# A change to a kernel

A Trainium2 kernel in raw Bass. Each change is traced through the code before it is run; then its result is given, and at the end why.

## The inputs

From the reference program:

~~~python
kernel_name = 'mk_sandwich_d2_jaxref_r8_1ccd9b'
~~~

The reference program's inputs, by name, type and shape:

~~~text
L0_attn_x: float32 [1, 1024, 256]
L0_attn_Wq: float32 [256, 256]
L0_attn_bq: float32 [256]
L0_attn_Bq: float32 [16, 256]
L0_attn_Aq: float32 [256, 16]
L0_attn_Wk: float32 [256, 256]
L0_attn_bk: float32 [256]
L0_attn_Bk: float32 [16, 256]
L0_attn_Ak: float32 [256, 16]
L0_attn_Wv: float32 [256, 256]
L0_attn_bv: float32 [256]
L0_attn_Bv: float32 [16, 256]
L0_attn_Av: float32 [256, 16]
L0_attn_Wo: float32 [256, 256]
L0_attn_bo: float32 [256]
L0_attn_Bo: float32 [16, 256]
L0_attn_Ao: float32 [256, 16]
L0_ffn_Wg: float32 [2, 256, 8]
L0_ffn_bg: float32 [2, 8]
L0_ffn_Wup: float32 [6, 256, 128]
L0_ffn_bup: float32 [6, 128]
L0_ffn_Wsw: float32 [6, 128, 128]
L0_ffn_bsw: float32 [6, 128]
L0_ffn_Wdn: float32 [6, 128, 256]
L0_ffn_bdn: float32 [6, 256]
L0_ffn_Wsu: float32 [256, 256]
L0_ffn_bsu: float32 [256]
L0_ffn_Wsa: float32 [128, 128]
L0_ffn_bsa: float32 [128]
L0_ffn_Wsd: float32 [256, 256]
L0_ffn_bsd: float32 [256]
L1_attn_Wq: float32 [256, 256]
L1_attn_Wk: float32 [256, 64]
L1_attn_Wv: float32 [256, 64]
L1_attn_Wo: float32 [256, 256]
L1_ffn_router_w: float32 [8, 256]
L1_ffn_gate_w: float32 [8, 512, 256]
L1_ffn_up_w: float32 [8, 512, 256]
L1_ffn_down_w: float32 [8, 256, 512]
~~~

## The kernel

This version passes the check below. Parts that the changes do not touch are left out, as marked.

~~~python
from contextlib import ExitStack
import numpy as np
import concourse.bass as bass
from concourse import mybir
F32 = mybir.dt.float32
F32R = mybir.dt.float32r
BF16 = mybir.dt.bfloat16
ALU = mybir.AluOpType
ACT = mybir.ActivationFunctionType
AX = mybir.AxisListType
P = 128
T = 1024
NT = T // P
HALF = 512
D = 256
NC = D // P
HEADS, HD = 16, 16
GROUPS, GH = 4, 4
PARTS = 3
Q_SLOT = [0, 0, 0, 1, 1, 2]
K_SLOT = [0, 1, 2, 0, 1, 0]
SLOTS = len(Q_SLOT)
KS = SLOTS * HD
KM = KS + PARTS
VW = HD + 1
BIG = -3.0e38
EPS = 1e-5
N0 = 8
E0 = 6
ROUNDS = 2
E1 = 8
I1 = 512 // P
# ... lines 33 to 38 stand in the diff
    with ctx:
        ctx.enter_context(nc.sbuf_tensor("arena", [P, ARENA], mybir.dt.uint8))
        build(nc, a, out, ctx)
def build(nc, a, out, ctx):
    K = 1024
    base = nc.sbuf_base - ARENA
    def sb(name, shape, dt, at):
        size = int(np.prod(shape[1:])) * (2 if dt == BF16 else 4)
        assert at % 32 == 0 and at + size <= ARENA, (name, at, size)
        return nc.alloc_sbuf_tensor_at(name, shape, dt, offset=base + at)
    A_, C_, D_, E_, F_, G_, H_, I_, J_ = (0, 24 * K, 56 * K, 80 * K, 96 * K, 105 * K, 129 * K, 177 * K, 189 * K)
    x_res = sb("x_res", [P, NT, D], F32, A_)
    xhi = sb("xhi", [P, NC, T], F32R, A_ + 8 * K)
# ... lines 52 to 57 stand in the diff
    rot = sb("rot", [P, 2, 2, HALF], F32, E_ + 8 * K)
    o_t = sb("o_t", [P, 2, HALF], F32, E_)
    attn = sb("attn", [P, NT, D], F32, E_ + 4 * K)
    vaug = sb("vaug", [P, NT, 288], F32, F_)
    pt = sb("pt", [P, 6, 2, HALF], F32, G_)
    wqkv_hi = sb("wqkv_hi", [P, 3, NC, D], F32R, G_)
    wqkv_lo = sb("wqkv_lo", [P, 3, NC, D], F32R, G_ + 6 * K)
# ... lines 65 to 74 left out
    ident_b = small("ident_b", [P, P], BF16)
# ... lines 76 to 78 left out
    mask_b = small("mask_b", [P, 2, P], BF16)
# ... lines 80 to 89 left out
    mx = small("mx", [P, 2, 16, 2], F32)
# ... lines 91 to 94 left out
    rden = small("rden", [P, 2, 4, GH], F32)
# ... lines 96 to 103 left out
    w_up_hi, w_up_lo = (sb(f"w_up_{i}", [P, N0, NC, P], F32R, H_ + 20 * K * j) for j, i in enumerate(("hi", "lo")))
    w_sw_hi, w_sw_lo = (sb(f"w_sw_{i}", [P, N0, P], F32R, H_ + 8 * K + 20 * K * j) for j, i in enumerate(("hi", "lo")))
    w_dn_hi, w_dn_lo = (sb(f"w_dn_{i}", [P, N0, D], F32R, H_ + 12 * K + 20 * K * j) for j, i in enumerate(("hi", "lo")))
    wg_sb = small("wg_sb", [P, ROUNDS, NC, 8], F32)
    res_t = sb("res_t", [P, NC, T], F32, C_)
    xc_t = sb("xc_t", [P, NC, T], F32, C_ + 8 * K)
    wb0 = sb("wb0", [P, 2, E0, HALF], F32, C_ + 16 * K)
# ... lines 111 to 126 left out
    w1q_hi, w1q_lo = (sb(f"w1q_{i}", [P, 2, NC, D], F32R, G_ + 6784 * j) for j, i in enumerate(("hi", "lo")))
    w1k_hi, w1k_lo = (sb(f"w1k_{i}", [P, 2, NC, P], F32R, G_ + 4096 + 6784 * j) for j, i in enumerate(("hi", "lo")))
    w1v_hi, w1v_lo = (sb(f"w1v_{i}", [P, NC, 64], F32R, G_ + 6144 + 6784 * j) for j, i in enumerate(("hi", "lo")))
    rope = sb("rope", [P, 2, T], F32, G_ + 14 * K)
    w1 = [[sb(f"w1_{n}{b}", [P, 3, 1024], F32R, H_ + 24 * K * b + 12 * K * j) for j, n in enumerate(("hi", "lo"))]
          for b in range(2)]
    raw1 = [stage, sb("stage2", [P, 3072], F32, D_)]
    wb1 = sb("wb1", [P, E1, T], F32, C_)
# ... lines 135 to 150 left out
    PS = ctx.enter_context(nc.psum_tensor("PS", [P, 8, HALF], F32))
    sems = {}
    def sem(name):
        assert name not in sems, name
        sems[name] = ctx.enter_context(nc.semaphore(name))
        return sems[name]
    class Stage:
# ... lines 158 to 173 left out
    scr_q = nc.dram_tensor("scr_q", [2, PARTS, P, T], BF16).ap()
    scr_k = nc.dram_tensor("scr_k", [2, PARTS, P, T], BF16).ap()
# ... lines 176 to 183 left out
    class Start(Stage):
# ... lines 185 to 208 left out
            for m in range(4):
                for c in range(NC):
                    mm = pe.matmul(PS[:, 4 + m, D * c:D * c + D], lora[:, 1, m, P * c:P * c + P], lora[:, 0, m, :],
                                   start=True, stop=True)
                mm.then_inc(s_lora, 1)
        @staticmethod
        def gpsimd(pool):
# ... lines 216 to 221 stand in the diff
        y = sem("norm_done_by_act")
        y_dve = sem("norm_done_by_dve")
        norms = act_tiles = dve_tiles = 0
        def __init__(self, act_tiles):
            self.stat0, self.pool0, self.y0 = 2 * NT * Norm.norms, 2 * POWER_STEPS * Norm.norms, Norm.act_tiles
            self.y0_dve = Norm.dve_tiles
            Norm.norms += 1
            Norm.act_tiles += act_tiles
            Norm.dve_tiles += NT - act_tiles
# ... lines 231 to 252 left out
        def apply_dve(self, dve, hf, src, dst):
            dve.wait_ge(self.step, self.pool0 + POWER_STEPS * hf + 2)
            for t in range(4 * hf, 4 * hf + 4):
                dve.tensor_scalar(dst(t), src(t), mv[:, t, 0:1], rstd[:, t:t + 1], ALU.subtract, ALU.mult)\
                   .then_inc(self.y_dve, 1)
    def norms(tag, work, src=None, wait_src=None, wait_x=None, transposed=True, keep=None,
              split_later=False):
# ... lines 260 to 271 stand in the diff
                    for hf in range(2):
                        wait_src(dve, hf)
                        post.moments(dve, hf, src)
                for hf in range(2):
                    if src:
                        for t in range(4 * hf, 4 * hf + 4):
                            dve.wait_ge(post.y, post.y0 + t + 1)
                            dve.tensor_tensor(x_res[:, t, :], x_res[:, t, :], work[:, t, :], ALU.add).then_inc(s_new, 1)
                        dve.wait_ge(s_new, 4 * hf + 4)
# ... lines 281 to 283 left out
                        pre.moments(dve, hf, lambda t: x_res[:, t, :])
                if transposed:
                    pre.apply_dve(dve, 1, lambda t: x_res[:, t, :], lambda t: work[:, t, :])
                    if not split_later:
                        Norms.split(dve)
            @staticmethod
            def split(dve):
# ... lines 291 to 300 stand in the diff
                    if n:
                        for hf in range(2):
                            n.power(pool, hf)
            @staticmethod
            def tensor(pe):
                if transposed:
                    pe.wait_ge(s_id, 16)
                    for hf in range(2):
                        if hf == 0:
                            pe.wait_ge(pre.y, pre.y0 + 4)
                        else:
                            pe.wait_ge(pre.y_dve, pre.y0_dve + 4)
                        for c in range(NC):
# ... lines 314 to 320 stand in the diff
                    for hf in range(2):
                        post.apply(act, hf, src, lambda t: work[:, t, :])
                if transposed:
                    if wait_x:
                        wait_x(act, 0)
                    pre.apply(act, 0, lambda t: x_res[:, t, :], lambda t: work[:, t, :])
# ... lines 327 to 339 stand in the diff
    def bank_tile(t):
        return PS[:, 4 + t // 2, D * (t % 2):D * (t % 2) + D]
    xn = sb("xn", [P, NT, D], F32, G_ + 12 * K)
    pre0 = norms("pre0", xn, wait_x=lambda eng, hf: eng.wait_ge(s_x[hf], 16), split_later=True)
    s_weff = sem("w_eff")
    s_whi = sem("w_eff_hi")
    s_wlo = sem("w_eff_lo")
    def w0(m, lo):
        if m == 3:
            return wo_lo if lo else wo_hi
        return (wqkv_lo if lo else wqkv_hi)[:, m, :, :]
    class Weights0(Stage):
        @staticmethod
        def vector(dve):
# ... lines 354 to 358 left out
            pre0.split(dve)
            for m in range(4):
                dve.wait_ge(s_whi, m + 1)
                dve.tensor_tensor(w0(m, 1)[:], weff[:, m, :, :], w0(m, 0)[:].bitcast(F32), ALU.subtract)\
                   .then_inc(s_wlo, 1)
        @staticmethod
        def scalar(act):
            for m in range(4):
                act.wait_ge(s_weff, m + 1)
                act.activation(w0(m, 0)[:], weff[:, m, :, :], ACT.Copy).then_inc(s_whi, 1)
    class Constants(Stage):
        @staticmethod
        def gpsimd(pool):
# ... lines 372 to 375 left out
            pool.memset(ka[0][96:99, :, :], 1.0).then_inc(s_cst_b, 1)
            pool.wait_ge(s_cst_b, 3)
            pool.memset(ka[1][96:99, :, :], 1.0).then_inc(s_cst_b, 1)
# ... lines 379 to 381 left out
            pool.tensor_copy(ident_b[:], ident[:]).then_inc(s_cst_b, 1)
            pool.wait_ge(s_cst_b, 5)
            pool.tensor_copy(mask_b[:], mask_raw[:]).then_inc(s_cst_b, 1)
# ... lines 385 to 389 left out
            pool.tensor_tensor(bo_st[32:64, :], bo_b[32:64, :], bo_st[32:64, :].bitcast(F32), ALU.subtract)\
                .then_inc(s_cst_b, 1)
    stages.append(pre0)
# ... lines 393 to 402 left out
    def split_parts(tag, units):
        s_f = sem(tag + "_f32")
        s_p1, s_d, s_p2, s_p3 = (sem(tag + x) for x in ("_part1", "_rest", "_part2", "_part3"))
        class Split:
            f, p1, d, p2, p3 = s_f, s_p1, s_d, s_p2, s_p3
            @staticmethod
            def free(eng, n):
                if n >= 2:
                    eng.wait_ge(s_p1, n - 1)
                    eng.wait_ge(s_d, n - 1)
            @staticmethod
            def act_first(act, n):
                dst, hf = units[n]
                act.wait_ge(s_f, n + 1)
                act.activation(dst[:, 0, HALF * hf:HALF * hf + HALF], qf[:, n % 2, :], ACT.Copy).then_inc(s_p1, 1)
            @staticmethod
            def act_second(act, n):
                dst, hf = units[n]
                act.wait_ge(s_d, n + 1)
                act.activation(dst[:, 1, HALF * hf:HALF * hf + HALF], qd[:, n % 2, :], ACT.Copy).then_inc(s_p2, 1)
# ... lines 423 to 429 left out
            def dve_first(dve, n):
                dst, hf = units[n]
                Split.dve_free(dve, n)
                dve.tensor_tensor(qd[:, n % 2, :], qf[:, n % 2, :], dst[:, 0, HALF * hf:HALF * hf + HALF],
                                  ALU.subtract).then_inc(s_d, 1)
            @staticmethod
            def dve_second(dve, n):
                dst, hf = units[n]
                dve.wait_ge(s_p2, n + 1)
                dve.wait_ge(s_d, n + 1)
                dve.tensor_tensor(dst[:, 2, HALF * hf:HALF * hf + HALF], qd[:, n % 2, :],
                                  dst[:, 1, HALF * hf:HALF * hf + HALF], ALU.subtract).then_inc(s_p3, 1)
# ... lines 442 to 445 left out
    s_v0 = sem("v0_product")
    s_vaug0 = sem("v0_ready")
    s_scr0 = [sem(f"qk0_in_scratch{m}") for m in range(2)]
    def store_parts0(sp, m):
        for op, scr in enumerate((scr_q, scr_k)):
            sp.wait_ge(split0.p3, 4 * m + 2 * op + 2)
            sp.dma_start(scr[m].rearrange("s p t -> p s t"), parts[2 * m + op][:]).then_inc(s_scr0[m], 16)
    class Project0(Stage):
        @staticmethod
# ... lines 455 to 461 stand in the diff
                product(pe, PS[:, 4 + n % 2, :],
                        lambda c: wqkv_hi[:, op, c, P * m:P * m + P], lambda c: wqkv_lo[:, op, c, P * m:P * m + P],
                        lambda c: xhi[:, c, h], lambda c: xlo[:, c, h], NC).then_inc(s_qk0, 1)
            for n in range(NT):
                t = slice(P * n, P * n + P)
                if n >= 4:
                    pe.wait_ge(s_vaug0, n - 3)
                product(pe, PS[:, (6, 7, 2, 3)[n % 4], 0:D], lambda c: xhi[:, c, t], lambda c: xlo[:, c, t],
# ... lines 470 to 481 left out
        def vector(dve):
            for n, (op, m, hf) in enumerate(units0):
                split0.dve_free(dve, n)
                dve.scalar_tensor_tensor(qd[:, n % 2, :], PS[:, 4 + n % 2, :], bqk[:, op, m:m + 1],
                                         parts[2 * m + op][:, 0, HALF * hf:HALF * hf + HALF], ALU.add, ALU.subtract)\
# ... lines 487 to 491 left out
            for n in range(NT):
                dve.wait_ge(s_v0, n + 1)
                dve.tensor_tensor(vaug[:, n, 0:HEADS * VW].rearrange("p (h w) -> p h w", w=VW)[:, :, 0:HD],
                                  PS[:, (6, 7, 2, 3)[n % 4], 0:D].rearrange("p (h w) -> p h w", w=HD),
                                  bv_b[:].rearrange("p (h w) -> p h w", w=HD), ALU.add).then_inc(s_vaug0, 1)
# ... lines 497 to 500 left out
    def attention(tag, causal, s_scr, scr_count, v_ready, kv_heads, store_rest, extra_pool=None):
        units = [(g, qh) for g in range(GROUPS) for qh in range(2)]
        steps, tstart = [], []
        for u, (g, qh) in enumerate(units):
            tstart.append(len(steps))
            for kt in range(4 * (qh + 1) if causal else NT):
                steps.append((u, kt, max(0, P * kt - HALF * qh) if causal else 0))
        tstart.append(len(steps))
        NS = len(steps)
        tiles, send = [], []
        for u, (g, qh) in enumerate(units):
            for hl in range(GH):
                for qt in range(4):
                    keys = P * (4 * qh + qt + 1) if causal else T
                    for kh in range(-(-keys // HALF)):
                        tiles.append((u, hl, qt, kh, min(HALF, keys - HALF * kh)))
            send.append(len(tiles))
        assert len(tiles) == 4 * NS
        n_kh = [1 if causal and qh == 0 else 2 for g, qh in units]
        s_s = sem(tag + "_scores")
        s_max = sem(tag + "_tile_max")
# ... lines 522 to 524 left out
        s_nmT = sem(tag + "_max_transposed")
        s_nmE = sem(tag + "_max_evacuated")
        s_nmR = [sem(f"{tag}_max_rows{i}") for i in range(2)]
        s_T = sem(tag + "_scoresT")
        s_e = sem(tag + "_exp")
        s_pv = sem(tag + "_pv")
        s_oE = sem(tag + "_out_evacuated")
# ... lines 532 to 559 stand in the diff
            attn_ready = s_at
            pv = s_pv
            n_steps = NS
            @staticmethod
            def sync(sp):
# ... lines 565 to 586 stand in the diff
                    if v >= 2:
                        pool.wait_ge(s_nmT, v - 1)
                    k = NM * v
                    pool.tensor_copy(nmp[:, b, 0, :], nmd[:, b, :]).then_inc(s_nm, 1)
                    pool.wait_ge(s_nm, k + 1)
                    pool.tensor_tensor(nmf[:, b, :], nmd[:, b, :], nmp[:, b, 0, :], ALU.subtract).then_inc(s_nm, 1)
                    pool.wait_ge(s_nm, k + 2)
                    pool.tensor_copy(nmp[:, b, 1, :], nmf[:, b, :]).then_inc(s_nm, 1)
                    pool.wait_ge(s_nm, k + 3)
                    pool.tensor_tensor(nmp[:, b, 2, :], nmf[:, b, :], nmp[:, b, 1, :], ALU.subtract).then_inc(s_nm, 1)
                    if extra_pool:
                        extra_pool(pool, v)
            @staticmethod
            def tensor(pe):
                misc = [None]
                def misc_free():
                    if misc[0]:
                        pe.wait_ge(*misc[0])
# ... lines 605 to 620 stand in the diff
                    pe.wait_ge(s_nm, NM * v + NM)
                    pe.transpose(PS[0:48, 7, 0:64].bitcast(BF16), nmp[:, v % 2, :, :].rearrange("p s r -> p (s r)"),
                                 ident_b[:]).then_inc(s_nmT, 1)
                    misc[0] = (s_nmE, v + 1)
                def out_tiles(v):
                    misc_free()
                    pe.wait_ge(s_oE, v + 1)
# ... lines 628 to 631 left out
                def pv(s):
                    u, kt, q0 = steps[s]
                    g, qh = units[u]
                    pe.wait_ge(s_e, 2 * s + 2)
                    if kt == 0 and u >= 1:
                        pe.wait_ge(s_oE, u)
                    last = s == tstart[u + 1] - 1
                    for hl in range(GH):
                        w = VW * (g if k_once else GH * g + hl)
                        m = pe.matmul(PS[32 * hl:32 * hl + 32, 6, q0:HALF], vaug[:, kt, w:w + 32],
# ... lines 642 to 653 stand in the diff
                            while done < send[v]:
                                s_tile(done)
                                done += 1
                            max_rows(v)
                        if s == tstart[v + 1] + 2:
                            out_tiles(v)
                    if s < NS:
                        u, kt, q0 = steps[s]
                        g, qh = units[u]
                        if s == tstart[u]:
                            pe.wait_ge(s_nmR[u % 2], 48 * (u // 2 + 1))
                        for pr in range(2):
                            pair = 2 * s + pr
                            if pair >= 2:
                                pe.wait_ge(s_e, pair - 1)
                            for hl in (2 * pr, 2 * pr + 1):
# ... lines 670 to 676 stand in the diff
                            m.then_inc(s_T, 1)
                            for _ in range(1):
                                if done < tiles_before(s + 1):
                                    s_tile(done)
                                    done += 1
                    if 1 <= s <= NS:
                        pv(s - 1)
                    if s < NS:
                        while done < tiles_before(s + 1):
                            s_tile(done)
                            done += 1
                    assert s < NS or done == len(tiles)
            @staticmethod
            def scalar(act):
                def max_evac(v):
# ... lines 692 to 694 left out
                    act.activation(nmt[:, v % 2, :], PS[0:48, 7, 0:64].bitcast(BF16), ACT.Copy).then_inc(s_nmE, 1)
                max_evac(0)
                for s in range(NS + 1):
                    for v in range(1, len(units)):
                        if s == max(1, tstart[v] - 3):
                            max_evac(v)
                    if s < NS:
                        q0 = steps[s][2]
                        for pr in range(2):
# ... lines 704 to 707 left out
                            act.activation(pt[:, pair % 6, :, q0:HALF], PS[:, 2 + 2 * pr:4 + 2 * pr, q0:HALF],
                                           ACT.Exp, scale=0.25).then_inc(s_e, 1)
                    for v in range(len(units)):
                        if s == tstart[v + 1]:
# ... lines 712 to 714 left out
                            act.activation(o_t[:, v % 2, :], PS[:, 6, :], ACT.Copy).then_inc(s_oE, 1)
            @staticmethod
            def vector(dve):
                def normalise(v):
                    g, qh = units[v]
# ... lines 720 to 723 left out
                    dve.reciprocal(rden[:, v % 2, :, :], o[:, :, :, HD]).then_inc(s_rd, 1)
                    dve.wait_ge(s_rd, v + 1)
                    dve.tensor_tensor(attn[:, 4 * qh:4 * qh + 4, GH * HD * g:GH * HD * (g + 1)]
                                      .rearrange("p t (h w) -> p t h w", w=HD), o[:, :, :, 0:HD],
                                      rden[:, v % 2, :, :].unsqueeze(3).broadcast_to([P, 4, GH, HD]), ALU.mult).then_inc(s_at, 1)
                todo = list(range(len(units)))
                for i in range(len(tiles)):
                    u, hl, qt, kh, w = tiles[i]
                    while todo and i >= tiles_before(tstart[todo[0] + 1] + 3) and tiles_before(tstart[todo[0] + 1] + 3) < len(tiles):
                        normalise(todo.pop(0))
# ... lines 734 to 740 stand in the diff
                        if u >= 2:
                            dve.wait_ge(s_nm, NM * (u - 2) + 2)
                        dve.tensor_reduce(nmd[:, u % 2, :], mx[:, u % 2, :, 0:n_kh[u]], AX.X, ALU.max, negate=True)\
                           .then_inc(s_neg, 1)
                while todo:
# ... lines 746 to 754 stand in the diff
            @staticmethod
            def tensor(pe):
                for hf in range(2):
                    pe.wait_ge(att.attn_ready, 7 + hf)
                    for c in range(NC):
# ... lines 760 to 770 stand in the diff
                        m = pe.matmul(bank_tile(n), sel[:, 0, :], bias[:], start=False, stop=True)
                    m.then_inc(s_o, 1)
            @staticmethod
# ... lines 774 to 788 stand in the diff
    up_raw = stage[:, 0:2048]
    CH = 512
    def flat(t):
        v = t[:]
        while v.ndim > 2:
            v = v.rearrange("p a b -> p (a b)") if v.ndim == 3 else v.rearrange("p a b c -> p (a b c)")
        return v
# ... lines 796 to 805 left out
    def split_f0(pool, v):
# ... lines 807 to 809 left out
        for n in range(2 * (v - 1), min(2 * v, len(f0_chunks))):
            piece, raw, hi, lo = f0_chunks[n]
# ... lines 812 to 815 left out
            pool.tensor_copy(hi, raw).then_inc(s_wf, 1)
            pool.wait_ge(s_wf, 2 * n + 1)
            pool.tensor_tensor(lo, raw, hi.bitcast(F32), ALU.subtract).then_inc(s_wf, 1)
# ... lines 819 to 827 left out
    post0 = pre_f0 = norms("to_f0", work0, bank_tile, lambda dve, hf: dve.wait_ge(out0.ready, 4 * hf + 4), keep=res_t)
# ... lines 829 to 840 left out
    class Steps:
        def __init__(self, s, at=0):
            self.sem, self.at = s, at
        def wait(self, eng, k):
            self.at += k
            eng.wait_ge(self.sem, self.at)
    def stack_weights(dve, step, w, st):
        dve.tensor_copy(st[:, :, 0:8], w[:]).then_inc(step.sem, 1)
        step.wait(dve, 1)
        dve.tensor_tensor(st[:, :, 32:40], w[:], st[:, :, 0:8].bitcast(F32), ALU.subtract).then_inc(step.sem, 1)
# ... lines 851 to 892 left out
    class Ffn0(Stage):
# ... lines 894 to 897 left out
        def tensor(pe):
            def gate(q):
# ... lines 900 to 902 left out
                if q < 2:
                    pe.wait_ge(pre_f0.kept, 2 * q + 2)
# ... lines 905 to 920 left out
                pe.wait_ge(s_gE, q + 1)
                if e:
                    pe.wait_ge(s_wbe, n)
                pe.matmul(PS[:, 7, :], sel[:, e, :], wt0[:, q % 2, :], start=True, stop=True).then_inc(s_wbm, 1)
            def up(k):
                q, n = divmod(k, N0)
# ... lines 927 to 933 stand in the diff
                    pe.wait_ge(s_g, k - 3)
                else:
                    pe.wait_ge(pre_f0.kept, k + 1)
                h = slice(HALF * hf, HALF * hf + HALF)
                product(pe, PS[:, k % 4, :], lambda c: w_up_hi[:, n, c, :], lambda c: w_up_lo[:, n, c, :],
                        lambda c: xhi[:, c, h], lambda c: xlo[:, c, h], NC).then_inc(s_up, 1)
# ... lines 940 to 980 left out
        def scalar(act):
            def keep_spread(k, first):
                for q in range(NQ):
                    for e in range(first, E0, 2):
                        if k == spread_slot(q, e):
# ... lines 986 to 988 left out
                            act.activation(wb0[:, q % 2, e, :], PS[:, 7, :], ACT.Copy).then_inc(s_wbe, 1)
            for k in range(NK0 + ULAG):
                for q in range(NQ):
                    if k == rows_slot(q):
# ... lines 993 to 995 left out
                        act.activation(wt0[:, q % 2, :], PS[0:96, 7, :], ACT.Copy).then_inc(s_gE, 1)
# ... lines 997 to 1006 left out
                if FLAG <= k <= NK0 + FLAG - 1:
# ... lines 1008 to 1011 left out
                    act.activation(g_hi[:, j % 3, :], f_g[:, j % 2, :], ACT.Copy).then_inc(s_ghi, 1)
# ... lines 1013 to 1020 left out
                if q is not None and q < 2:
                    for c in range(NC):
                        act.wait_ge(s_acc, 2 * q + c + 1)
                        act.activation(xhi[:, c, HALF * (q % 2):HALF * (q % 2) + HALF],
                                       xc_t[:, c, HALF * (q % 2):HALF * (q % 2) + HALF], ACT.Copy).then_inc(s_xh, 1)
        @staticmethod
        def vector(dve):
# ... lines 1028 to 1030 left out
            dve.tensor_tensor(bst[64:96, :], bst_raw[64:96, :], bst[64:96, :].bitcast(F32), ALU.subtract)\
               .then_inc(s_f0c, 1)
            dve.wait_ge(s_f0c, 3)
            def gate(q, part):
# ... lines 1035 to 1038 left out
                if part == 0:
# ... lines 1040 to 1045 left out
                    dve.tensor_reduce(g_m[:], gl[:], AX.X, ALU.max).then_inc(s_gs, 1)
                    dve.wait_ge(s_gs, at + 2)
                    dve.tensor_tensor(g_w[:], gl[:], g_m[:].unsqueeze(2).broadcast_to([P, 4, 8]), ALU.subtract)\
# ... lines 1049 to 1051 left out
                elif part == 1:
# ... lines 1053 to 1058 left out
                    dve.tensor_reduce(g_rank[:], g_gt[:], AX.X, ALU.add).then_inc(s_gs, 1)
                elif part == 2:
# ... lines 1061 to 1064 left out
                    dve.tensor_reduce(g_m[:], g_w[:], AX.X, ALU.add).then_inc(s_gs, 1)
# ... lines 1066 to 1072 left out
                    dve.tensor_tensor(wst[:, :, 32:40], gl[:], wst[:, :, 0:8].bitcast(F32), ALU.subtract).then_inc(s_gs, 1)
                    dve.tensor_copy(wst[:, :, 64:72], wst[:, :, 0:8].bitcast(F32)).then_inc(s_gs, 1)
            for k in range(NK0 + ULAG + 1):
                q = sum_slot(k - 1)
                if q is not None:
                    hf = q % 2
                    dve.wait_ge(s_dn, N0 * (q + 1))
                    if q == 0:
                        dve.wait_ge(pre_f0.kept, 4)
# ... lines 1082 to 1085 left out
                if FLAG <= k <= NK0 + FLAG - 1:
# ... lines 1087 to 1102 left out
                    dve.tensor_tensor(g_lo[:, j % 3, :], f_g[:, j % 2, :], g_hi[:, j % 3, :].bitcast(F32), ALU.subtract)\
                       .then_inc(s_glo, 1)
                if k < NK0:
# ... lines 1106 to 1108 left out
                    dve.scalar_tensor_tensor(h_lo[:, k % 2, :], PS[:, k % 4, :], b_up[:, k % N0:k % N0 + 1],
                                             h_hi[:, k % 2, :].bitcast(F32), ALU.add, ALU.subtract).then_inc(s_hlo, 1)
                q = sum_slot(k - 1)
                if q is not None and q < 2:
                    hf = q % 2
                    for c in range(NC):
                        h = slice(HALF * hf, HALF * hf + HALF)
                        dve.wait_ge(s_xh, 2 * q + c + 1)
                        dve.tensor_tensor(xlo[:, c, h], xc_t[:, c, h], xhi[:, c, h].bitcast(F32), ALU.subtract)\
# ... lines 1118 to 1160 left out
    for hi, lo, n in A1:
        for c in range(0, n, 512):
            w = min(512, n - c)
            a1_chunks.append((at, w, hi[:, c:c + w], lo[:, c:c + w]))
# ... lines 1165 to 1173 left out
    def attn1_hi(dve, n):
        c, w, hi, lo = a1_chunks[n]
# ... lines 1176 to 1178 left out
        dve.tensor_copy(hi, stage[:, c:c + w]).then_inc(s_a1h, 1)
    def attn1_lo(pool, n):
        c, w, hi, lo = a1_chunks[n]
        pool.wait_ge(s_a1h, n + 1)
        pool.tensor_tensor(lo, stage[:, c:c + w], hi.bitcast(F32), ALU.subtract).then_inc(s_a1, 1)
    def tokens_again(tag, src_t, wait_src):
        s_t = sem(tag + "_back")
        class Back(Stage):
            ready = s_t
            @staticmethod
            def tensor(pe):
                for t in range(NT):
# ... lines 1191 to 1195 left out
                    m.then_inc(s_t, 1)
        return Back
    if UPTO >= 2:
# ... lines 1199 to 1202 left out
        post_f0 = pre1 = norms("to_attn1", work_f0, bank_tile, lambda dve, hf: dve.wait_ge(back0.ready, 4 * hf + 4))
# ... lines 1204 to 1213 left out
    s_a1c = sem("attn1_constants")
    def store_parts1(sp, m):
        for i, (scr, n) in enumerate(((scr_q, 2), (scr_k, 4)) if m == 0 else ((scr_q, 6),)):
            sp.wait_ge(split1.p3, n)
            sp.dma_start(scr[m].rearrange("s p t -> p s t"), parts[2 * m + i][:]).then_inc(s_scr1[m], 16)
    class Project1(Stage):
        @staticmethod
# ... lines 1221 to 1227 stand in the diff
                for r in range(2):
                    if op == "q":
                        hi, lo = (lambda c: w1q_hi[:, r, c, P * m:P * m + P]), (lambda c: w1q_lo[:, r, c, P * m:P * m + P])
                    else:
                        hi, lo = (lambda c: w1k_hi[:, r, c, :]), (lambda c: w1k_lo[:, r, c, :])
                    mm = product(pe, PS[:, 4 + 2 * (n % 2) + r, :], hi, lo, lambda c: xhi[:, c, h], lambda c: xlo[:, c, h], NC)
                mm.then_inc(s_qk1, 1)
            for n in range(NT):
                t = slice(P * n, P * n + P)
                mm = product(pe, PS[:, 2, 64 * n:64 * n + 64], lambda c: xhi[:, c, t], lambda c: xlo[:, c, t],
# ... lines 1238 to 1247 left out
        def gpsimd(pool):
# ... lines 1249 to 1251 left out
            pool.memset(ka[0][96:99, :, :], 1.0).then_inc(s_a1c, 1)
# ... lines 1253 to 1259 left out
        def vector(dve):
# ... lines 1261 to 1278 left out
            dve.tensor_copy(vaug[:, :, 0:GROUPS * VW].rearrange("p t (h w) -> p t h w", w=VW)[:, :, :, 0:HD],
                            PS[:, 2, :].rearrange("p (t h w) -> p t h w", t=NT, w=HD)).then_inc(s_vaug1, 1)
# ... lines 1281 to 1286 left out
    def load_expert(eng, e):
        if e >= 2:
            eng.wait_ge(s_w1l, 3 * (e - 1))
        eng.dma_start(raw1[e % 2][:], a["w_f1"][e]).then_inc(s_w1_ld[e % 2], 16)
    def split_hi(eng, e, piece, on_scalar):
        c = slice(1024 * piece, 1024 * piece + 1024)
        if piece == 0:
            eng.wait_ge(s_w1_ld[e % 2], 16 * (e // 2 + 1))
        src, dst = raw1[e % 2][:, c], w1[e % 2][0][:, piece, :]
        if on_scalar:
            eng.activation(dst, src, ACT.Copy).then_inc(s_w1h, 1)
        else:
            eng.tensor_copy(dst, src).then_inc(s_w1h, 1)
    def split_lo(pool, e, piece):
        c = slice(1024 * piece, 1024 * piece + 1024)
        pool.wait_ge(s_w1h, 3 * e + piece + 1)
        pool.tensor_tensor(w1[e % 2][1][:, piece, :], raw1[e % 2][:, c], w1[e % 2][0][:, piece, :].bitcast(F32),
                           ALU.subtract).then_inc(s_w1l, 1)
# ... lines 1305 to 1315 left out
    if UPTO >= 3:
        stages.append(Project1)
        att1 = attention("att1", True, s_scr1, (32, 16), lambda pe: pe.wait_ge(s_vaug1, 1), GROUPS, store_parts1, early_experts)
# ... lines 1319 to 1322 left out
        post1 = pre_f1 = norms("to_f1", work1, bank_tile, lambda dve, hf: dve.wait_ge(out1.ready, 4 * hf + 4), keep=x1_t)
# ... lines 1324 to 1345 left out
    class Router(Stage):
# ... lines 1347 to 1351 left out
        def tensor(pe):
            pe.wait_ge(s_rwl, 16)
            pe.wait_ge(pre_f1.kept, 4)
            for t in range(NT):
                for c in range(NC):
                    m = pe.matmul(PS[:, 4, 8 * t:8 * t + 8], x1_t[:, c, P * t:P * t + P], rw_sb[:, c, :],
# ... lines 1358 to 1364 stand in the diff
                m.then_inc(s_rT, 1)
            for n in range(2 * E1):
                e, hf = divmod(n, 2)
                pe.wait_ge(s_rE, hf + 1)
                if n >= 4:
                    k = (n - 4) // 2 + 1
# ... lines 1371 to 1374 left out
        def scalar(act):
            act.wait_ge(s_rs, 3)
            act.activation(r_e[:], r_x[:], ACT.Exp).then_inc(s_rs, 1)
            for hf in range(2):
                act.wait_ge(s_rT, hf + 1)
                act.activation(wt1[:, HALF * hf:HALF * hf + HALF], PS[0:96, 5 + hf, :], ACT.Copy).then_inc(s_rE, 1)
            for n in range(0, 2 * E1, 2):
                act.wait_ge(s_w1m, n + 1)
                act.activation(wb1[:, n // 2, 0:HALF], PS[:, n % 4, :], ACT.Copy).then_inc(s_w1a, 1)
        @staticmethod
        def vector(dve):
# ... lines 1386 to 1390 left out
            dve.tensor_reduce(r_m[:], r_l[:], AX.X, ALU.max).then_inc(s_rs, 1)
            st.wait(dve, 1)
            dve.tensor_tensor(r_x[:], r_l[:], r_m[:].unsqueeze(2).broadcast_to([P, NT, 8]), ALU.subtract)\
               .then_inc(s_rs, 1)
            st.wait(dve, 2)
            dve.tensor_reduce(r_m[:], r_e[:], AX.X, ALU.add).then_inc(s_rs, 1)
# ... lines 1397 to 1405 left out
            dve.tensor_reduce(r_x[:], r_gt[:], AX.X, ALU.add).then_inc(s_rs, 1)
# ... lines 1407 to 1415 left out
    class Ffn1(Stage):
        @staticmethod
        def tensor(pe):
            def gate_up(k):
# ... lines 1420 to 1424 left out
                hi, lo = w1[e % 2]
                for j, (s_done, bank, s_used) in enumerate(((s_ga, 4, s_f1s), (s_u, 6, s_f1g))):
# ... lines 1427 to 1432 left out
                    product(pe, PS[:, bank + k % 2, :], lambda c: hi[:, j, 512 * c + P * i:512 * c + P * i + P],
                            lambda c: lo[:, j, 512 * c + P * i:512 * c + P * i + P],
                            lambda c: xhi[:, c, h], lambda c: xlo[:, c, h], NC).then_inc(s_done, 1)
            def down(k):
                e, r = divmod(k, 2 * I1)
                hf, i = divmod(r, I1)
                hi, lo = w1[e % 2]
                pe.wait_ge(s_f1l, k + 1)
                for m in range(NC):
                    mm = product(pe, PS[:, 2 * hf + m, :], lambda c: hi[:, 2, D * i + P * m:D * i + P * m + P],
                                 lambda c: lo[:, 2, D * i + P * m:D * i + P * m + P],
# ... lines 1444 to 1452 left out
        def scalar(act):
            for k in range(NK1 + 1):
# ... lines 1455 to 1459 left out
                if k >= 1:
# ... lines 1461 to 1464 left out
                    act.activation(m_ghi[:, j % 3, :], m_g[:, j % 2, :], ACT.Copy).then_inc(s_f1h, 1)
# ... lines 1466 to 1470 left out
            for hf in range(2):
                act.wait_ge(s_f1d, NK1 - (I1 if hf == 0 else 0))
                act.activation(y1_t[:, 0, HALF * hf:HALF * hf + HALF], PS[:, 2 * hf, :], ACT.Copy).then_inc(s_y1, 1)
                act.activation(y1_t[:, 1, HALF * hf:HALF * hf + HALF], PS[:, 2 * hf + 1, :], ACT.Copy).then_inc(s_y1, 1)
        @staticmethod
        def vector(dve):
            for k in range(NK1):
# ... lines 1478 to 1486 left out
                dve.tensor_tensor(m_glo[:, k % 3, :], m_g[:, k % 2, :], m_ghi[:, k % 3, :].bitcast(F32), ALU.subtract)\
# ... lines 1488 to 1516 left out
    class Store(Stage):
# ... lines 1518 to 1527 left out
    def _(sp):
# ... lines 1529 to 1531 left out
    def _(pool):
# ... lines 1533 to 1535 left out
    def _(act):
# ... lines 1537 to 1539 left out
    def _(dve):
# ... lines 1541 to 1543 left out
    def _(pe):
        for stage_of in stages:
            stage_of.tensor(pe)
def host(inputs):
# ... lines 1548 to 1581 left out
    turn = np.arange(D) // HD * HD + (np.arange(D) + HD // 2) % HD
# ... lines 1583 to 1586 left out
    inv = np.power(np.float32(10000), (np.float32(-2) * np.arange(HD // 2, dtype=np.float32) / np.float32(HD)))
    ang = np.arange(T, dtype=np.float32)[:, None] * inv[None].astype(np.float32)
    cos, sin = np.tile(np.cos(ang), (1, 2)).T, np.tile(np.sin(ang), (1, 2)).T
    sin = np.concatenate([-sin[:HD // 2], sin[HD // 2:]])
    d["rope"] = np.stack([np.tile(cos, (P // HD, 1)), np.tile(sin, (P // HD, 1))], 1).astype(np.float32)
# ... lines 1592 to 1608 left out
~~~

## The check

Each version is built for the chip and then run in the instruction-level simulator with its race detector on. The run must end, and the outputs must be finite and agree with the reference within bounds. A version can fail by a data race, a semaphore race, a deadlock, NaN or inf, wrong values, a read of memory that it has not written, or a refusal by the build. The simulator fills memory that was never written with NaN and refuses most reads of bytes that still belong to an earlier tile. The race detector takes semaphore waits and drains, with what follows from them, as order. Queue order serves between TensorE's matmuls and transposes, except in the row-tile case below; on another engine it does not order a compute instruction's write after an earlier compute instruction's read, whatever the distance. It also counts as data races, when nothing orders them, two engines on one PSUM bank and 32-partition quadrant, reads included; two matmuls from different row tiles of one tiling mode into one bank and quadrant; and two Pool instructions in which different Q7 cores both read or both write the same 16 partitions, the cores being counted from each operand's start partition. A wait on an engine's compute instruction covers its earlier compute instructions. Most reads of SBUF or PSUM bytes last written under another tensor's name are refused, padding included.

## Change 1, to the kernel above

~~~diff
--- before.py
+++ after.py
@@ -33,6 +33,8 @@
 TOP_P = 0.9
 ARENA = 212480
 UPTO = 4
+AHEAD = 3
+EARLY = 14
 LEAD = 12
 def program(nc, a, out):
     ctx = ExitStack()
@@ -52,6 +54,7 @@
     xlo = sb("xlo", [P, NC, T], F32R, A_ + 16 * K)
     qa = [sb(f"qa{i}", [P, 2, GH, HALF], BF16, C_ + 8 * K * i) for i in range(2)]
     ka = [sb(f"ka{i}", [P, GH, T], BF16, C_ + 16 * K + 8 * K * i) for i in range(2)]
+    qa2 = sb("qa2", [P, 2, GH, HALF], BF16, C_ + 24 * K)
     parts = [sb(f"parts{i}", [P, PARTS, T], BF16, D_ + 6 * K * i) for i in range(4)]
     qf = sb("qf", [P, 2, HALF], F32, E_)
     qd = sb("qd", [P, 2, HALF], F32, E_ + 4 * K)
@@ -216,6 +219,14 @@
             pool.memset(mhalf[:], -0.5).then_inc(s_cst_b, 1)
     stages.append(Start)
     POWER_STEPS = 4
+    class Turned:
+        t = sem("features_transposed")
+        hi = sem("features_hi")
+        lo = sem("features_lo")
+        count = 0
+        def __init__(self):
+            self.base = 2 * NC * Turned.count
+            Turned.count += 1
     class Norm:
         stat = sem("norm_stats")
         step = sem("norm_power")
@@ -260,12 +271,10 @@
         post = Norm(NT) if src else None
         pre = Norm(NT // 2) if transposed else None
         s_new = sem(tag + "_x")
-        s_t = sem(tag + "_transposed") if transposed else None
-        s_hi = sem(tag + "_hi") if transposed else None
-        s_lo = sem(tag + "_lo") if transposed else None
+        turned = Turned() if transposed else None
         s_keep = sem(tag + "_kept") if keep else None
         class Norms(Stage):
-            x, hi, lo, kept = s_new, s_hi, s_lo, s_keep
+            x, features, kept = s_new, turned, s_keep
             @staticmethod
             def vector(dve):
                 if src:
@@ -291,10 +300,10 @@
                 for hf in range(2 if transposed else 0):
                     for c in range(NC):
                         k = 2 * hf + c
-                        dve.wait_ge(s_hi, k + 1)
+                        dve.wait_ge(turned.hi, turned.base + k + 1)
                         dve.tensor_tensor(xlo[:, c, HALF * hf:HALF * hf + HALF], PS[:, k, :],
                                           xhi[:, c, HALF * hf:HALF * hf + HALF].bitcast(F32), ALU.subtract)\
-                           .then_inc(s_lo, 1)
+                           .then_inc(turned.lo, 1)
             @staticmethod
             def gpsimd(pool):
                 for n in (post, pre):
@@ -314,7 +323,7 @@
                             for i in range(4):
                                 m = pe.transpose(PS[:, 2 * hf + c, P * i:P * i + P],
                                                  work[:, 4 * hf + i, P * c:P * c + P], ident[:])
-                            m.then_inc(s_t, 1)
+                            m.then_inc(turned.t, 1)
             @staticmethod
             def scalar(act):
                 if src:
@@ -327,13 +336,13 @@
                     for hf in range(2):
                         for k in (2 * hf, 2 * hf + 1):
                             c = k % 2
-                            act.wait_ge(s_t, k + 1)
+                            act.wait_ge(turned.t, turned.base + k + 1)
                             act.activation(xhi[:, c, HALF * hf:HALF * hf + HALF], PS[:, k, :], ACT.Copy)\
-                               .then_inc(s_hi, 1)
+                               .then_inc(turned.hi, 1)
                         if keep:
                             for k in (2 * hf, 2 * hf + 1):
                                 c = k % 2
-                                act.wait_ge(s_lo, k + 1)
+                                act.wait_ge(turned.lo, turned.base + k + 1)
                                 act.activation(keep[:, c, HALF * hf:HALF * hf + HALF], PS[:, k, :], ACT.Copy)\
                                    .then_inc(s_keep, 1)
         return Norms
@@ -455,7 +464,7 @@
         def tensor(pe):
             pe.wait_ge(s_wlo, 3)
             for n, (op, m, hf) in enumerate(units0):
-                pe.wait_ge(pre0.lo, 2 * hf + 2)
+                pe.wait_ge(pre0.features.lo, pre0.features.base + 2 * hf + 2)
                 if n >= 2:
                     pe.wait_ge(split0.d, n - 1)
                 h = slice(HALF * hf, HALF * hf + HALF)
@@ -532,28 +541,37 @@
         s_oT = sem(tag + "_out_transposed")
         s_rd = sem(tag + "_reciprocal")
         s_at = sem(tag + "_attn")
-        s_ld = [sem(f"{tag}_operands{i}") for i in range(2)]
         k_once = kv_heads == GROUPS
-        per_q, per_k = 2 * SLOTS * 16, SLOTS * 16
-        def operands(eng, g):
-            eng.wait_ge(s_ld[g % 2], (g // 2 + 1) * (per_q + (0 if k_once else per_k)) + (per_k if k_once else 0)
-                        if (not k_once or g % 2 == 0) else (g // 2 + 1) * per_q)
-            if k_once and g % 2 == 1:
-                eng.wait_ge(s_ld[0], per_q + per_k)
-        def load(sp, g):
+        qbuf = qa + [qa2] if k_once else qa
+        NB = len(qbuf)
+        s_k0 = sem(f"{tag}_keys_of_first")
+        s_k = [] if k_once else [sem(f"{tag}_keys{i}") for i in range(2)]
+        s_q = [[sem(f"{tag}_queries{i}_{qh}") for qh in range(2)] for i in range(NB)]
+        PER_LOAD = SLOTS * 16
+        def operands(eng, g, qh):
+            if k_once or g == 0:
+                eng.wait_ge(s_k0, PER_LOAD)
+            else:
+                eng.wait_ge(s_k[g % 2], PER_LOAD * ((g + 1) // 2))
+            eng.wait_ge(s_q[g % NB][qh], PER_LOAD * (g // NB + 1))
+        def load_q(eng, g):
             m, off = g // 2, 64 * (g % 2)
-            for i in range(SLOTS):
-                for qh in range(2):
-                    sp.dma_start(qa[g % 2][HD * i:HD * i + HD, qh, :, :],
-                                 scr_q[m, Q_SLOT[i], off:off + 64, HALF * qh:HALF * qh + HALF]
-                                 .rearrange("(h d) t -> d h t", h=GH)).then_inc(s_ld[g % 2], 16)
+            for qh in range(2):
+                for i in range(SLOTS):
+                    eng.dma_start(qbuf[g % NB][HD * i:HD * i + HD, qh, :, :],
+                                  scr_q[m, Q_SLOT[i], off:off + 64, HALF * qh:HALF * qh + HALF]
+                                  .rearrange("(h d) t -> d h t", h=GH)).then_inc(s_q[g % NB][qh], 16)
+        def load_k(eng, g):
+            m, off = g // 2, 64 * (g % 2)
             if not k_once or g == 0:
                 for i in range(SLOTS):
-                    sp.dma_start(ka[g % 2][HD * i:HD * i + HD, :, :],
-                                 scr_k[m, K_SLOT[i], off:off + 64, :].rearrange("(h d) t -> d h t", h=GH))\
-                      .then_inc(s_ld[g % 2], 16)
+                    eng.dma_start(ka[g % 2][HD * i:HD * i + HD, :, :],
+                                  scr_k[m, K_SLOT[i], off:off + 64, :].rearrange("(h d) t -> d h t", h=GH))\
+                       .then_inc(s_k[g % 2] if g else s_k0, 16)
         def kop(g, hl):
             return (ka[0], g) if k_once else (ka[g % 2], hl)
+        def s_banks(i):
+            return 6 if i < send[0] + EARLY else 2
         def tiles_before(s):
             return min(len(tiles), 4 * (s + LEAD))
         class Att(Stage):
@@ -565,22 +583,29 @@
                 def scratch(m):
                     sp.wait_ge(s_scr[m], scr_count[m])
                 scratch(0)
-                load(sp, 0)
+                load_q(sp, 0)
                 store_rest(sp, 1)
-                load(sp, 1)
+                load_k(sp, 1)
+                load_q(sp, 1)
+                if NB == 3:
+                    scratch(1)
+                    load_q(sp, 2)
                 for v in range(len(units)):
                     g, qh = units[v]
                     sp.wait_ge(s_nmE, v + 1)
                     for p in range(PARTS):
-                        sp.dma_start(qa[g % 2][KS + p:KS + p + 1, qh, :, :].rearrange("p h c -> p (h c)")
+                        sp.dma_start(qbuf[g % NB][KS + p:KS + p + 1, qh, :, :].rearrange("p h c -> p (h c)")
                                      .rearrange("p (r c) -> p r c", c=P),
                                      nmt[16 * p:16 * p + 16, v % 2, :]).then_inc(s_nmR[v % 2], 16)
-                    if qh == 0 and 1 <= g <= 2:
+                    if qh == 0 and 1 <= g <= GROUPS - NB:
                         scratch(1)
                         sp.wait_ge(s_T, 2 * tstart[2 * g])
-                        load(sp, g + 1)
+                        load_k(sp, g + NB - 1)
+                        load_q(sp, g + NB - 1)
             @staticmethod
             def gpsimd(pool):
+                pool.wait_ge(s_scr[0], scr_count[0])
+                load_k(pool, 0)
                 for v in range(len(units)):
                     b = v % 2
                     pool.wait_ge(s_neg, v + 1)
@@ -605,16 +630,16 @@
                 def s_tile(i):
                     u, hl, qt, kh, w = tiles[i]
                     g, qh = units[u]
-                    if i == 0 or units[tiles[i - 1][0]][0] != g:
-                        operands(pe, g)
-                    if i >= 2:
-                        pe.wait_ge(s_max, i - 1)
+                    if i == 0 or tiles[i - 1][0] != u:
+                        operands(pe, g, qh)
+                    if i >= s_banks(i):
+                        pe.wait_ge(s_max, i + 1 - s_banks(i))
                     kb, kx = kop(g, hl)
                     diag = causal and HALF * kh + w == P * (4 * qh + qt + 1)
-                    m = pe.matmul(PS[:, i % 2, 0:w], qa[g % 2][0:KS, qh, hl, P * qt:P * qt + P],
+                    m = pe.matmul(PS[:, i % s_banks(i), 0:w], qbuf[g % NB][0:KS, qh, hl, P * qt:P * qt + P],
                                   kb[0:KS, kx, HALF * kh:HALF * kh + w], start=True, stop=not diag)
                     if diag:
-                        m = pe.matmul(PS[:, i % 2, w - P:w], ident_b[:], mask_b[:, 0, :], start=False, stop=True)
+                        m = pe.matmul(PS[:, i % s_banks(i), w - P:w], ident_b[:], mask_b[:, 0, :], start=False, stop=True)
                     m.then_inc(s_s, 1)
                 def max_rows(v):
                     misc_free()
@@ -642,12 +667,16 @@
                                       pt[:, (2 * s + hl // 2) % 6, hl % 2, q0:HALF], start=kt == 0, stop=last)
                     m.then_inc(s_pv, 1)
                 pe.wait_ge(s_cst_b, CONSTS)
+                v_ready(pe)
                 first = send[0]
                 for i in range(first):
                     s_tile(i)
-                v_ready(pe)
-                done = first
-                max_rows(0)
+                for i in range(first, first + EARLY):
+                    if i == first + AHEAD:
+                        max_rows(0)
+                    s_tile(i)
+                done = first + EARLY
+                pe.wait_ge(s_max, done)
                 for s in range(NS + 4):
                     for v in range(len(units)):
                         if v >= 1 and s == max(1, tstart[v] - 3):
@@ -670,7 +699,7 @@
                                 kb, kx = kop(g, hl)
                                 diag = causal and P * kt >= HALF * qh
                                 m = pe.matmul(PS[:, 2 + hl, q0:HALF], kb[0:KM, kx, P * kt:P * kt + P],
-                                              qa[g % 2][0:KM, qh, hl, q0:HALF], start=True, stop=not diag)
+                                              qbuf[g % NB][0:KM, qh, hl, q0:HALF], start=True, stop=not diag)
                                 if diag:
                                     m = pe.matmul(PS[:, 2 + hl, q0:q0 + P], ident_b[:], mask_b[:, 1, :],
                                                   start=False, stop=True)
@@ -734,7 +763,7 @@
                     dve.wait_ge(s_s, i + 1)
                     if hl == 0 and qt == 0 and kh == 0 and u >= 2:
                         dve.wait_ge(s_neg, u - 1)
-                    dve.tensor_reduce(mx[:, u % 2, 4 * hl + qt, kh:kh + 1], PS[:, i % 2, 0:w], AX.X, ALU.max)\
+                    dve.tensor_reduce(mx[:, u % 2, 4 * hl + qt, kh:kh + 1], PS[:, i % s_banks(i), 0:w], AX.X, ALU.max)\
                        .then_inc(s_max, 1)
                     if i + 1 == send[u]:
                         dve.wait_ge(s_max, i + 1)
@@ -746,9 +775,7 @@
                     normalise(todo.pop(0))
         return Att
     def out_projection(tag, att, wo_ready, bias):
-        s_t = sem(tag + "_transposed")
-        s_hi = sem(tag + "_hi")
-        s_lo = sem(tag + "_lo")
+        turned = Turned()
         s_o = sem(tag + "_product")
         class Out(Stage):
             ready = s_o
@@ -760,11 +787,11 @@
                         for i in range(4):
                             m = pe.transpose(PS[:, 2 * hf + c, P * i:P * i + P],
                                              attn[:, 4 * hf + i, P * c:P * c + P], ident[:])
-                        m.then_inc(s_t, 1)
+                        m.then_inc(turned.t, 1)
                 wo_ready(pe)
                 for n in range(NT):
                     t = slice(P * n, P * n + P)
-                    pe.wait_ge(s_lo, 2 * (n // 4) + 2)
+                    pe.wait_ge(turned.lo, turned.base + 2 * (n // 4) + 2)
                     m = product(pe, bank_tile(n), lambda c: xhi[:, c, t], lambda c: xlo[:, c, t],
                                 lambda c: wo_hi[:, c, :], lambda c: wo_lo[:, c, :], NC, stop=bias is None)
                     if bias is not None:
@@ -774,15 +801,15 @@
             def scalar(act):
                 for k in range(4):
                     hf, c = divmod(k, 2)
-                    act.wait_ge(s_t, k + 1)
-                    act.activation(xhi[:, c, HALF * hf:HALF * hf + HALF], PS[:, k, :], ACT.Copy).then_inc(s_hi, 1)
+                    act.wait_ge(turned.t, turned.base + k + 1)
+                    act.activation(xhi[:, c, HALF * hf:HALF * hf + HALF], PS[:, k, :], ACT.Copy).then_inc(turned.hi, 1)
             @staticmethod
             def vector(dve):
                 for k in range(4):
                     hf, c = divmod(k, 2)
-                    dve.wait_ge(s_hi, k + 1)
+                    dve.wait_ge(turned.hi, turned.base + k + 1)
                     dve.tensor_tensor(xlo[:, c, HALF * hf:HALF * hf + HALF], PS[:, k, :],
-                                      xhi[:, c, HALF * hf:HALF * hf + HALF].bitcast(F32), ALU.subtract).then_inc(s_lo, 1)
+                                      xhi[:, c, HALF * hf:HALF * hf + HALF].bitcast(F32), ALU.subtract).then_inc(turned.lo, 1)
         return Out
     s_wf_ld = [sem(f"ffn0_weights_loaded{i}") for i in range(2)]
     s_wf = sem("ffn0_weights_split")
@@ -927,7 +954,7 @@
                 hf = q % 2
                 if n == 0:
                     if q < 2:
-                        pe.wait_ge(pre_f0.lo, 2 * hf + 2)
+                        pe.wait_ge(pre_f0.features.lo, pre_f0.features.base + 2 * hf + 2)
                     else:
                         pe.wait_ge(s_xl, 2 * (q - 1))
                 if k >= 4:
@@ -1221,7 +1248,7 @@
         def tensor(pe):
             pe.wait_ge(s_a1, len(a1_chunks))
             for n, (op, m, hf) in enumerate(units1):
-                pe.wait_ge(pre1.lo, 2 * hf + 2)
+                pe.wait_ge(pre1.features.lo, pre1.features.base + 2 * hf + 2)
                 if n >= 2:
                     pe.wait_ge(s_sin, n - 1)
                 h = slice(HALF * hf, HALF * hf + HALF)
@@ -1358,7 +1385,7 @@
                                   start=c == 0, stop=c == NC - 1)
             m.then_inc(s_rm, 1)
             pe.wait_ge(s_rs, RSTEPS)
-            pe.wait_ge(pre_f1.lo, 4)
+            pe.wait_ge(pre_f1.features.lo, pre_f1.features.base + 4)
             for hf in range(2):
                 for i in range(4):
                     m = pe.transpose(PS[0:96, 5 + hf, P * i:P * i + P], wst1[:, 4 * hf + i, :].bitcast(F32), ident[:])
~~~

### Trace

1. Hunks in order.
   - Constants `AHEAD = 3`, `EARLY = 14`.
   - New tensor `qa2` at `C_ + 24 * K`, 8 KiB per partition, on `ka[1]`'s bytes.
   - Class `Turned`: three shared semaphores t, hi, lo, with a base per user. `norms` moves onto it (PE t, ACT hi, DVE lo), and `Project0` waits through `features`.
   - Attention: `s_ld` becomes `s_k0`, `s_k`, `s_q[buf][qh]`; `load` becomes `load_q` and `load_k`; `NB` is 2 or 3; `s_banks` is added.
   - Sync reorders its loads. Pool loads the first keys.
   - `s_tile` rotates over 6 PSUM banks (0 to 5) for early tiles and 2 later. `v_ready` moves up and `max_rows(0)` moves into the early tiles. DVE's reduce follows the bank index.
   - `out_projection`, `Ffn0`, `Project1`, `Router` wait through `Turned`.

2. `Turned` bases. `base = 2 * NC * count` = 4·count. Each user adds exactly 4 to each semaphore: k = 0..3 in `norms` and in `Out`. The printed constructions come in the order pre0, to_f0, to_attn1, to_f1, which is stage order. The calls of `out_projection` are in left-out lines. `Norm` already keeps class-wide running bases of the same kind, and `out0` and `out1` follow their attentions. With out0 second, its bases give waits 5..8 and to_f0's give 9..12.

3. Can different increments meet one wait? t is raised only by PE, hi only by ACT, lo only by DVE, each in program order. `pre0.split` runs in `Weights0` on DVE, before `Out.vector`. A value such as lo ≥ 6 has one possible meaning. A late waiter, `pe.wait_ge(pre_f1.features.lo, pre_f1.features.base + 4)`, is also cumulative. Closed.

4. Key and query counts. PER_LOAD = 6·16 = 96.
   - NB = 2: g = 0 uses `s_k0` ≥ 96. g = 1 waits for `s_k[1]` ≥ 96·(2//2) = 96. g = 2 waits for `s_k[0]` ≥ 96·(3//2) = 96, and its only earlier load went to `s_k0`. g = 3 waits for `s_k[1]` ≥ 192. Queries at g//2+1 give 96, 96, 192, 192.
   - NB = 3: keys only through `s_k0`. Queries g = 0,1,2 wait for 96, g = 3 waits for 192 on buffer 0.
   Each half is 6 DMAs of 16, so every wait is the full sum of the transfers issued. A second load on one semaphore is issued after `sp.wait_ge(s_T, 2 * tstart[2 * g])`, which follows PE's waits on the first load.

5. Reuse of the query buffers. NB = 3: `1 <= g <= GROUPS - NB` leaves g = 1, and v = 2 loads g = 3 into `qbuf[0]`. s_T ≥ 2·tstart[2] means that both units of group 0 have finished their transposed scores. Their row-max tiles stand earlier in PE's program, and matmuls complete in program order by the Trainium skill's TensorE page. NB = 2: g = 1 loads 2 and g = 2 loads 3, into buffers whose group ended at tstart[2g]. Nothing loaded is still being read.

6. Could sync now deadlock? At v = 2 the three row DMAs are issued before the `s_T` wait. PE needs `s_nmR` for units 0 and 1 to reach tstart[2], and those come from v = 0, 1. With NB = 3, `scratch(1)` comes after `store_rest(sp, 1)`, whose source is projection splits that precede attention on their engines. The m = 1 store raises `s_scr[1]` to 16. No cycle.

7. Pool's first key load. `pool.wait_ge(s_scr[0], scr_count[0])` is the full completion of the m = 0 stores: in att0 two DMAs, in att1 32. Source and destination are both BF16, so no cast. It writes `ka[0]` partitions 0..95; the memset rows are 96..98, disjoint. `s_k0` is waited by PE before the first matmul. The later att1 store into `scr_k[0]` comes after att0's PE work, hence after this read finished. Pool's wait holds back no Pool instruction that the m = 0 stores need: projection's Pool work is earlier on the same queue.

8. `qa2` bytes. C_+24K..C_+32K is `ka[1]`, which `kop` never selects under `k_once`; `wb0` (C_+16K..C_+40K) also covers it. Is a stale name read? PE reads rows 0..95 (`0:KS`) and 0..98 (`0:KM`). Rows 0..95 come from `load_q` into `qbuf[2]`, all six slots and both halves; rows 96, 97, 98 from `qbuf[g % NB][KS + p...]`. All are written under `qa2`. The load waits for `scratch(1)`, after the final splits of Project1, so the readers of `wb0` in Ffn0 are behind. `wb1`, at `C_`, covers them too and is written only in `Router`, after att1; any others would be in left-out lines. No arena growth occurs.

9. Row-max banks. If att0 is full attention, send[0] = 32 and the six-bank range is i < 46; causal att1 has send[0] = 16 and range i < 30. Tile 6 waits for s_max ≥ 1, so tile 0 in bank 0 was read. Tile 45: bank 3, wait 40, and the previous holder 39 is the 40th reduction. DVE uses the same `i % s_banks(i)`. At the switch `pe.wait_ge(s_max, done)` requires 46, so banks 0 to 5 are all drained. Tile 46: bank 0, wait 45, already met. In att1, done = 30: tile 30 takes bank 0.

10. Do the early tiles meet scoresT or exp? `PS[:, 2 + hl, ...]` is first written in the s loop, after the s_max wait. Exp reads banks 2..5 only after that, while later tiles use banks 0 and 1. Bank 6 (pv) and bank 7 (transposed maxima) are outside the range. Of these accesses, no two by different engines share a bank with nothing ordering them.

11. Previous holders of banks 2..5. Project0 put V in banks 6, 7, 2, 3 and q/k in 4, 5. DVE reads q/k, then V, in that order; its q/k read uses `parts[...]` slot 0, ordered after ACT's first part. `v_ready(pe)` now stands before tile 0. att0's lambda is left out, but it already guarded banks 2 and 3 and `vaug`. In att1 it is `s_vaug1, 1`: a DVE copy after the preceding `vector` body. Project1's q/k products use banks 4..7, with the last unit pair possibly unread at `s_q[0]`. If the rotation loop lies in lines 1261 to 1278, before the copy, the wait covers DVE's reads. A separate ACT reader of bank 4 or 5 would be in left-out lines; `s_sin` as the reuse guard points to DVE as the last reader. Left as the residual doubt.

12. `max_rows(0)` at i = first + 3. It waits for `s_nm` ≥ 4, needing s_neg ≥ 1, needing DVE to reduce tiles 0..31 (or 0..15), all issued. DVE then takes tiles of unit 1 into `mx[:, 1]`. `misc[0]` is None, and bank 7's V tile is covered by the moved `v_ready`. ACT's `max_evac(0)` is its first attention operation. The remaining 11 tiles need only s_max, raised by DVE without waiting for PE's transpose.

13. Unit ranges. Tiles 32..45 lie in unit 1 (32..63), and 16..29 lie in causal unit 1 (16..47). `operands(pe, 0, 1)` is met by the initial `load_q(sp, 0)`. The loop resumes with done 46 or 30 below `tiles_before(1)` = 52, and the final assertion still holds. Waits are taken at every unit change, so each query half is waited before its transposed scores.

14. Semaphore number. Six users of `Turned` drop 18 names to 3; each attention goes from 2 names to 7, adding 10. The total falls by 5.

15. Weighing. No certain fault appears. The riskiest access is the early tile in banks 2 to 5, closed at entry by `v_ready(pe)` moved ahead, and at exit by `pe.wait_ge(s_max, done)`. What remains is an unseen reader of banks 4 and 5 in Project1. The forecast is a pass.

Verdict before the run: it passes the check (chance of passing: 84 in 100).

### Result

The version passed the check.

## Why change 1 passed

A near version failed with a data race:

~~~text
PsumBankConflict: PSUM bank conflict (core 0): PE WRITE(PS) and the earlier DVE READ(PS) both use PSUM bank 2, partitions 0-31, and nothing orders them: the earlier instruction is DVE instruction #55 and engine PE is only synchronized with DVE instructions through #52.
Prior Instruction I-3100 : DVE TensorTensor wait:S[v0_product]>=7 out=[dt.float32@vaug_66_set+1728:[[2304, 128], [17, 16], [1, 16]]] in=[dt.float32@PS_set+1024:[[4096, 128], [1, 256]], dt.float32@bv_b_82_set:[[256, 128], [1, 256]]] op=AluOpType.add  update:S[v0_ready]++1
[cut]
~~~

From that version to this one:

~~~diff
--- before.py
+++ after.py
@@ -34,5 +34,5 @@
 ARENA = 212480
 UPTO = 4
-AHEAD = 5
+AHEAD = 3
 EARLY = 14
 LEAD = 12
@@ -668,4 +668,5 @@
                     m.then_inc(s_pv, 1)
                 pe.wait_ge(s_cst_b, CONSTS)
+                v_ready(pe)
                 first = send[0]
                 for i in range(first):
@@ -676,5 +677,4 @@
                     s_tile(i)
                 done = first + EARLY
-                v_ready(pe)
                 pe.wait_ge(s_max, done)
                 for s in range(NS + 4):
~~~

The place most likely to break is the entry to the six-bank rotation. `PS[:, i % s_banks(i), 0:w]` now puts tile 2 in bank 2, where `Project0` kept its V product for `n = 6` (`(6, 7, 2, 3)[n % 4]`). PE's own last wait there, `pe.wait_ge(s_vaug0, n - 3)` at `n = 7`, covers only the first four V reads.

The near version placed `v_ready(pe)` after all the early tiles. Its message names the DVE add that waits for `v0_product` 7, which is V tile 6, as #55. PE was synchronized through #52, which by that spacing is V tile 3. The writer is likely score tile 2, since the message does not print it.

Here `v_ready(pe)` stands before the first `s_tile`, so the V reads are done before any score tile. Before this change tiles used banks 0 and 1 only, and `v_ready(pe)` preceded every write to bank 2 onward. `AHEAD` 5 or 3 only moves `max_rows(0)`, which comes long after score tile 2 either way, so it cannot protect that write. At the exit, `pe.wait_ge(s_max, done)` protects scoresT in banks 2 to 5.

The deciding rule, two engines on one bank and quadrant with nothing between them, is in the message and the Trainium skill's PSUM page.

On a chip. No chip run of this version is shown, and a pass in the simulator leaves that open.

The trace in hindsight. The forecast was right. Step 11 decided it, by naming banks 2 and 3 and the moved `v_ready(pe)`, with steps 9 and 10 for the rotation and its exit. Recounted: waits 1 and 40 for tiles 6 and 45, 46 and 30 for `done`, 52 for `tiles_before(1)`, 96 and 192 for the operand loads, and five fewer semaphores.

Steps 2, 7, 8 and 11 leaned on left-out lines: the `out_projection` calls, att0's `scr_count`, the other tensors on those bytes and the body of att0's `v_ready`. The pass settles for the checker step 11's doubt about an unread bank 4 or 5 in `Project1`, and the stage order assumed in step 2.

To carry over. When a rotation over PSUM banks is widened, find the last reader of each added bank in the preceding stage, and check that a wait covering that read stands before the first write, not merely before the stage's older use of the bank.
